# A change to a kernel

A Trainium2 kernel in Tile. Each change is traced through the code before it is run; then its result is given, and at the end why.

## The inputs

The reference program's inputs, by name, type and shape:

~~~text
L0_attn_x: float32 [4, 512, 256]
L0_attn_wq: float32 [2048, 256]
L0_attn_wk: float32 [512, 256]
L0_attn_wv: float32 [512, 256]
L0_attn_wo: float32 [256, 2048]
L0_attn_key_weights: float32 [16]
L0_ffn_router_w: float32 [256, 8]
L0_ffn_router_b: float32 [8]
L0_ffn_expert_w: float32 [8, 256, 256]
L0_ffn_expert_b: float32 [8, 256]
L0_ffn_proj_w: float32 [256, 256]
L0_ffn_proj_b: float32 [256]
L0_ffn_norm_w: float32 [256]
~~~

## The kernel

This version passes the check below.

~~~python
import math
from contextlib import ExitStack
import concourse.bass as bass
import concourse.tile as tile
from concourse import mybir
from concourse.masks import make_causal_mask, make_identity
from concourse._compat import with_exitstack
F32 = mybir.dt.float32
AF = mybir.ActivationFunctionType
ALU = mybir.AluOpType
AX = mybir.AxisListType
P = 128
B = 4
S = 512
D = 256
H = 16
KV = 4
G = H // KV
HD = 128
E = 8
NC = D // P
NT = S // P
HALF = HD // 2
BL = 32
NB = P // BL
LN_EPS = 1e-5
RMS_EPS = 1e-6
LOWEST = -3.0e38
@with_exitstack
def macaron_kernel(ctx: ExitStack, tc: tile.TileContext, x, wq, wk, wv, wo, key_weights, router_w, router_b,
                   expert_w, expert_b, proj_w, proj_b, norm_w, cos, sin, ramp, out):
    nc = tc.nc
    const = ctx.enter_context(tc.tile_pool(name="const", bufs=1))
    work = ctx.enter_context(tc.tile_pool(name="work", bufs=2))
    small = ctx.enter_context(tc.tile_pool(name="small", bufs=3))
    psum = ctx.enter_context(tc.tile_pool(name="psum", bufs=2, space=bass.MemoryType.PSUM))
    xs = [const.tile([P, NT, D], F32, tag=f"x{b}", name=f"x{b}") for b in range(B)]
    rw = const.tile([P, NC, E], F32, tag="rw", name="rw")
    rb = const.tile([P, E], F32, tag="rb", name="rb")
    rmp = const.tile([P, E], F32, tag="rmp", name="rmp")
    ew = const.tile([P, NC, E * D], F32, tag="ew", name="ew")
    eb = const.tile([P, E * D], F32, tag="eb", name="eb")
    pw = const.tile([P, NC, D], F32, tag="pw", name="pw")
    pb = const.tile([P, D], F32, tag="pb", name="pb")
    nw = const.tile([P, D], F32, tag="nw", name="nw")
    wq_sb = const.tile([P, NC, H * HD], F32, tag="wq", name="wq_sb")
    wk_sb = const.tile([P, NC, KV * HD], F32, tag="wk", name="wk_sb")
    wv_sb = const.tile([P, NC, KV * HD], F32, tag="wv", name="wv_sb")
    wo_sb = const.tile([P, H, D], F32, tag="wo", name="wo_sb")
    kws = const.tile([P, H], F32, tag="kws", name="kws")
    cos_sb = const.tile([P, S], F32, tag="cos", name="cos_sb")
    sin_sb = const.tile([P, S], F32, tag="sin", name="sin_sb")
    def load_x(b):
        nc.sync.dma_start(xs[b], x[b * S : (b + 1) * S, :].rearrange("(t p) d -> p t d", p=P))
    load_x(0)
    nc.scalar.dma_start(rw, router_w.rearrange("(c p) e -> p c e", p=P))
    nc.scalar.dma_start(rb, router_b.partition_broadcast(P))
    nc.scalar.dma_start(rmp, ramp.partition_broadcast(P))
    ew_v = ew.rearrange("p c (e f) -> p c e f", f=D)
    for j in range(4):
        for c in range(NC):
            nc.sync.dma_start(
                ew_v[:, c, 2 * j : 2 * j + 2, :],
                expert_w[2 * j : 2 * j + 2, c * P : (c + 1) * P, :].rearrange("e p f -> p e f"),
            )
    nc.scalar.dma_start(eb, expert_b.rearrange("e f -> (e f)").partition_broadcast(P))
    nc.scalar.dma_start(pw, proj_w.rearrange("(c p) f -> p c f", p=P))
    nc.scalar.dma_start(pb, proj_b.partition_broadcast(P))
    nc.scalar.dma_start(nw, norm_w.partition_broadcast(P))
    for b in range(1, B):
        load_x(b)
    nc.sync.dma_start(wk_sb, wk.rearrange("(c p) n -> p c n", p=P))
    nc.sync.dma_start(wv_sb, wv.rearrange("(c p) n -> p c n", p=P))
    nc.sync.dma_start(cos_sb, cos)
    nc.sync.dma_start(sin_sb, sin)
    nc.sync.dma_start(kws, key_weights.partition_broadcast(P))
    nc.sync.dma_start(wq_sb, wq.rearrange("(c p) n -> p c n", p=P))
    nc.sync.dma_start(wo_sb, wo)
    ident = const.tile([P, P], F32, tag="ident", name="ident")
    make_identity(nc, ident)
    mask = const.tile([P, S], F32, tag="mask", name="mask")
    nc.gpsimd.memset(mask[:, : S - P], 0.0)
    make_causal_mask(nc, mask[:, S - P :], mask_val=LOWEST)
    mhalf = const.tile([P, NT], F32, tag="mhalf", name="mhalf")
    nc.gpsimd.memset(mhalf, -0.5)
    nc.gpsimd.tensor_scalar_mul(nw, nw, 0.5)
    nc.gpsimd.tensor_scalar_mul(kws, kws, 1.0 / math.sqrt(HD))
    def layernorm(b, xn, who):
        mv = small.tile([P, NT, 2], F32, tag="mv", name=f"mv_{who}")
        rstd = small.tile([P, NT], F32, tag="rstd", name=f"rstd_{who}")
        for t in range(NT):
            st = small.tile([P, nc.vector.BN_STATS_DIM], F32, tag="st", name=f"st_{who}_{t}")
            nc.vector.bn_stats(st, xs[b][:, t, :])
            nc.vector.bn_aggr(mv[:, t, :], st)
        nc.gpsimd.tensor_scalar_add(rstd, mv[:, :, 1], LN_EPS)
        nc.gpsimd.tensor_tensor(rstd, rstd, mhalf, ALU.pow)
        for t in range(NT):
            nc.vector.tensor_scalar(
                xn[:, t, :], xs[b][:, t, :], mv[:, t, 0:1], rstd[:, t : t + 1], ALU.subtract, ALU.mult
            )
    def transposed(xn, who, tag, bufs):
        xnT = work.tile([P, NC, S], F32, tag=tag, name=f"xnT_{who}", bufs=bufs)
        for c in range(NC):
            pt = psum.tile([P, S], F32, tag="pt", name=f"ptx_{who}_{c}")
            for t in range(NT):
                nc.tensor.transpose(pt[:, t * P : (t + 1) * P], xn[:, t, c * P : (c + 1) * P], ident)
            nc.scalar.copy(xnT[:, c, :], pt)
        return xnT
    def ffn_route(f, b, within=False):
        who = f"f{f}_{b}"
        xn = work.tile([P, NT, D], F32, tag="xf", name=f"xn_{who}", bufs=1)
        layernorm(b, xn, who)
        xnT = transposed(xn, who, "xfT", 1)
        pl = psum.tile([P, NT, E], F32, tag="pj", name=f"pl_{who}")
        for t in range(NT):
            for c in range(NC):
                nc.tensor.matmul(
                    pl[:, t, :], xnT[:, c, t * P : (t + 1) * P], rw[:, c, :], start=(c == 0), stop=(c == NC - 1)
                )
        def st8(n):
            return small.tile([P, NT, E], F32, tag=n, name=f"{n}_{who}", bufs=1)
        def st1(n):
            return small.tile([P, NT], F32, tag=n, name=f"{n}_{who}", bufs=1)
        def wide(a):
            return a.unsqueeze(2).to_broadcast([P, NT, E])
        ramp_b = rmp.unsqueeze(1).to_broadcast([P, NT, E])
        def pick(values, n):
            top, last = st1(f"top{n}"), st1(f"last{n}")
            hit = st8(f"hit{n}")
            nc.vector.tensor_reduce(top, values, AX.X, ALU.max)
            nc.vector.tensor_tensor(hit, values, wide(top), ALU.is_equal)
            nc.vector.tensor_tensor(hit, hit, ramp_b, ALU.mult)
            nc.vector.tensor_reduce(last, hit, AX.X, ALU.max)
            nc.vector.tensor_tensor(hit, hit, wide(last), ALU.is_equal)
            return top, hit
        lg, rest, fw = st8("lg"), st8("rest"), st8("fw")
        nc.vector.tensor_tensor(lg, pl, rb.unsqueeze(1).to_broadcast([P, NT, E]), ALU.add)
        top1, hit1 = pick(lg, 1)
        nc.vector.scalar_tensor_tensor(rest, hit1, LOWEST, lg, ALU.mult, ALU.add)
        top2, hit2 = pick(rest, 2)
        e2, w1 = st1("e2"), st1("w1")
        nc.vector.tensor_tensor(e2, top2, top1, ALU.subtract)
        nc.scalar.activation(e2, e2, AF.Exp)
        nc.vector.tensor_scalar_add(w1, e2, 1.0)
        nc.vector.reciprocal(w1, w1)
        if within:
            nc.vector.tensor_scalar_mul(w1, w1, 0.5)
        nc.vector.tensor_tensor(e2, e2, w1, ALU.mult)
        nc.vector.tensor_tensor(hit1, hit1, wide(w1), ALU.mult)
        nc.vector.tensor_tensor(hit2, hit2, wide(e2), ALU.mult)
        nc.vector.tensor_tensor(fw, hit1, hit2, ALU.add)
        for t in range(NT):
            nc.gpsimd.tensor_tensor(xn[:, t, :], xn[:, t, :], pb, ALU.add)
        return xn, xnT, fw
    def ffn_experts(f, b, t, routed, within):
        _, xnT, fw = routed
        who = f"f{f}_{b}_{t}"
        acc = work.tile([P, D], F32, tag="acc", name=f"acc_{who}")
        for j in range(E // 2):
            ph = psum.tile(
                [P, 2 * D], F32, tag="pt" if within else "sc", name=f"ph_{who}_{j}", bufs=2 if within else 3
            )
            for c in range(NC):
                nc.tensor.matmul(
                    ph, xnT[:, c, t * P : (t + 1) * P], ew[:, c, 2 * j * D : (2 * j + 2) * D],
                    start=(c == 0), stop=(c == NC - 1),
                )
            h = work.tile([P, 2 * D], F32, tag="h", name=f"h_{who}_{j}")
            nc.vector.tensor_tensor(h, ph, eb[:, 2 * j * D : (2 * j + 2) * D], ALU.add)
            s = work.tile([P, 2 * D], F32, tag="tb", name=f"s_{who}_{j}", bufs=3)
            if within:
                nc.scalar.activation(s, h, AF.Tanh, scale=0.5)
                nc.vector.scalar_tensor_tensor(s, s, 1.0, h, ALU.add, ALU.mult)
            else:
                nc.scalar.activation(s, h, AF.Silu)
            for i in range(2):
                e = 2 * j + i
                if e == 0:
                    nc.vector.tensor_scalar_mul(acc, s[:, :D], fw[:, t, 0:1])
                else:
                    nc.vector.scalar_tensor_tensor(
                        acc, s[:, i * D : (i + 1) * D], fw[:, t, e : e + 1], acc, ALU.mult, ALU.add
                    )
        return acc
    def ffn_finish(f, b, t, routed, acc):
        xn, _, _ = routed
        who = f"f{f}_{b}_{t}"
        pt = psum.tile([P, NC, P], F32, tag="pt", name=f"ptc_{who}")
        for c in range(NC):
            nc.tensor.transpose(pt[:, c, :], acc[:, c * P : (c + 1) * P], ident)
        accT = work.tile([P, NC, P], F32, tag="accT", name=f"accT_{who}", bufs=1)
        nc.scalar.copy(accT, pt)
        po = psum.tile([P, D], F32, tag="pj", name=f"po_{who}")
        for c in range(NC):
            nc.tensor.matmul(po, accT[:, c, :], pw[:, c, :], start=(c == 0), stop=(c == NC - 1))
        y = xn[:, t, :]
        nc.vector.tensor_tensor(y, po, xn[:, t, :], ALU.add)
        sq = work.tile([P, 2 * D], F32, tag="h", name=f"sq_{who}")[:, :D]
        ms = small.tile([P, 1], F32, tag="ms", name=f"ms_{who}")
        nc.scalar.activation(sq, y, AF.Square, accum_out=ms)
        nc.gpsimd.tensor_scalar(ms, ms, 1.0 / D, RMS_EPS, ALU.mult, ALU.add)
        nc.gpsimd.tensor_tensor(ms, ms, mhalf[:, 0:1], ALU.pow)
        nc.vector.scalar_tensor_tensor(y, y, ms, nw, ALU.mult, ALU.mult)
        nc.gpsimd.tensor_tensor(xs[b][:, t, :], xs[b][:, t, :], y, ALU.add)
        if f == 1:
            r = b * S + t * P
            nc.sync.dma_start(out[r : r + P, :], xs[b][:, t, :])
    def rope(dst, ps, who, scale=None):
        tb = work.tile([P, S], F32, tag="tb", name=f"tb_{who}", bufs=3)
        lo, hi = slice(0, HALF), slice(HALF, HD)
        for o, i, table, t in ((slice(0, HD), slice(0, HD), cos_sb, dst), (lo, hi, sin_sb, tb), (hi, lo, sin_sb, tb)):
            if scale is None:
                nc.vector.tensor_tensor(t[o, :], ps[i, :], table[i, :], ALU.mult)
            else:
                nc.vector.scalar_tensor_tensor(t[o, :], ps[i, :], scale[i, :], table[i, :], ALU.mult, ALU.mult)
        nc.gpsimd.tensor_tensor(dst, dst, tb, ALU.add)
    def attn_prepare(b):
        who = f"a{b}"
        xn = work.tile([P, NT, D], F32, tag="xn", name=f"xn_{who}", bufs=1)
        layernorm(b, xn, who)
        xnT = transposed(xn, who, "xnT", 2)
        v = work.tile([P, NT, KV * HD], F32, tag="v", name=f"v_{who}")
        for t in range(NT):
            pv = psum.tile([P, KV * HD], F32, tag="pj", name=f"pv_{who}_{t}")
            for c in range(NC):
                nc.tensor.matmul(
                    pv, xnT[:, c, t * P : (t + 1) * P], wv_sb[:, c, :], start=(c == 0), stop=(c == NC - 1)
                )
            nc.scalar.copy(v[:, t, :], pv)
        return xnT, v
    def projected(xnT, w, h, who):
        ps = psum.tile([P, S], F32, tag="pj", name=f"pp_{who}")
        for c in range(NC):
            nc.tensor.matmul(
                ps, w[:, c, h * HD : (h + 1) * HD], xnT[:, c, :], start=(c == 0), stop=(c == NC - 1)
            )
        return ps
    def attn_k(b, kv, prep):
        kT = work.tile([P, S], F32, tag="kT", name=f"kT_{b}_{kv}")
        rope(kT, projected(prep[0], wk_sb, kv, f"k_{b}_{kv}"), f"k_{b}_{kv}")
        return kT
    def attn_q(b, h, prep):
        qT = work.tile([P, S], F32, tag="qT", name=f"qT_{b}_{h}", bufs=2 * G)
        rope(qT, projected(prep[0], wq_sb, h, f"q_{b}_{h}"), f"q_{b}_{h}", kws[:, h : h + 1])
        return qT
    def attn_scores(b, kv, ts, qs, kT):
        who = f"{b}_{kv}_{ts[0]}"
        run = sum(t + 1 for t in ts) * G * BL
        turned = work.tile([P, NB, NT * G * BL], F32, tag="turned", name=f"turned_{who}")
        first = 0
        for t in ts:
            n = (t + 1) * P
            nm = small.tile([P, G], F32, tag="nm", name=f"nm_{who}_{t}")
            sums = small.tile([P, G], F32, tag="sums", name=f"sums_{who}_{t}")
            place = turned[:, :, first * G * BL : (first + t + 1) * G * BL]
            prs = []
            for i in range(G):
                ps = psum.tile([P, S], F32, tag="sc", name=f"ps_{who}_{t}_{i}", bufs=3)
                nc.tensor.matmul(ps[:, :n], qs[i][:, t * P : n], kT[:, :n], start=True, stop=True)
                nc.vector.tensor_tensor_reduce(
                    out=ps[:, :n], in0=ps[:, :n], in1=mask[:, S - n :], scale=-1.0, scalar=-LOWEST,
                    op0=ALU.add, op1=ALU.min, accum_out=nm[:, i : i + 1],
                )
                pr = work.tile([P, S], F32, tag="pr", name=f"pr_{who}_{t}_{i}", bufs=5)
                nc.scalar.activation(
                    pr[:, :n], ps[:, :n], AF.Exp, bias=nm[:, i : i + 1], scale=-1.0, accum_out=sums[:, i : i + 1]
                )
                prs.append(pr)
            nc.vector.reciprocal(sums, sums)
            for i, pr in enumerate(prs):
                nc.scalar.mul(pr[:, :n], pr[:, :n], sums[:, i : i + 1])
                nc.vector.transpose(
                    place.rearrange("p c (j g q) -> p g j c q", g=G, q=BL)[:, i],
                    pr[:, :n].rearrange("p (j c k) -> p j c k", c=NB, k=BL),
                )
            first += t + 1
        prT = work.tile([P, NB, NT * G * BL], F32, tag="prT", name=f"prT_{who}")
        for a in range(NB):
            for c in range(NB):
                nc.sync.dma_start(
                    prT[c * BL : (c + 1) * BL, a, :run], turned[a * BL : (a + 1) * BL, c, :run]
                )
        return prT
    def attn_values(b, kv, ts, prT, v):
        oTs = []
        first = 0
        for t in ts:
            who = f"{b}_{kv}_{t}"
            po = psum.tile([P, G * P], F32, tag="po", name=f"pa_{who}", bufs=1)
            for j in range(t + 1):
                nc.tensor.matmul(
                    po.rearrange("p (a r) -> p a r", a=NB), v[:, j, kv * HD : (kv + 1) * HD],
                    prT[:, :, (first + j) * G * BL : (first + j + 1) * G * BL], start=(j == 0), stop=(j == t),
                )
            first += t + 1
            oT = work.tile([P, G, P], F32, tag="oT", name=f"oT_{who}")
            nc.scalar.copy(
                oT.rearrange("p g (a q) -> p g a q", a=NB), po.rearrange("p (a g q) -> p g a q", a=NB, g=G)
            )
            oTs.append((b, kv, t, oT))
        return oTs
    def attn_out(b, kv, t, oT):
        pw_ = psum.tile([P, D], F32, tag="pj", name=f"pw_{b}_{kv}_{t}")
        for i in range(G):
            nc.tensor.matmul(
                pw_, oT[:, i, :], wo_sb[:, kv * G + i, :], start=(i == 0), stop=(i == G - 1)
            )
        nc.vector.tensor_tensor(xs[b][:, t, :], pw_, xs[b][:, t, :], ALU.add)
    def ffn_steps(f, b, within):
        routed = ffn_route(f, b, within)
        yield
        late = None
        for t in range(NT):
            acc = ffn_experts(f, b, t, routed, within)
            if late is not None:
                ffn_finish(f, b, t - 1, routed, late)
            late = acc
            yield
        ffn_finish(f, b, NT - 1, routed, late)
        yield
    PARTS = ((0, 1), (2,), (3,))
    NU = KV * len(PARTS)
    groups = [(b, kv) for b in range(B) for kv in range(KV)]
    units = [(g, ts) for g in range(len(groups)) for ts in PARTS]
    prep, kTs, qTs = {}, {}, {}
    def project(g, heads):
        if g >= len(groups):
            return
        b, kv = groups[g]
        for i in heads:
            if i == 0:
                kTs[g] = attn_k(b, kv, prep[b])
            qTs[g, i] = attn_q(b, kv * G + i, prep[b])
    prTs = {}
    def score(n):
        if n < len(units):
            g, ts = units[n]
            prTs[n] = attn_scores(*groups[g], ts, [qTs[g, i] for i in range(G)], kTs[g])
    for _ in ffn_steps(0, 0, False):
        pass
    prep[0] = attn_prepare(0)
    project(0, range(G))
    score(0)
    project(1, (0,))
    score(1)
    waiting = []
    behind = []
    for n, (g, ts) in enumerate(units):
        b, kv = groups[g]
        u = n % NU
        if u == 0 and b + 1 < B:
            behind.append(ffn_steps(0, b + 1, True))
        if u == 1 and b > 0:
            behind.append(ffn_steps(1, b - 1, True))
        if u == NU // 2 + 1 and b + 1 < B:
            prep[b + 1] = attn_prepare(b + 1)
        part = PARTS.index(ts)
        project(g + (2 if part == 2 else 1), ((1, 2), (3,), (0,))[part])
        score(n + 2)
        for w in waiting:
            attn_out(*w)
        waiting = attn_values(b, kv, ts, prTs.pop(n), prep[b][1])
        while behind:
            try:
                next(behind[0])
                break
            except StopIteration:
                behind.pop(0)
    for w in waiting:
        attn_out(*w)
    for steps in behind:
        for _ in steps:
            pass
    for _ in ffn_steps(1, B - 1, False):
        pass
def kernel(**inputs):
    import numpy as np
    import concourse.bacc as bacc
    from concourse.bass_utils import run_bass_kernel_spmd
    def given(name):
        return np.asarray(inputs["L0_" + name])
    def rows(a):
        return np.ascontiguousarray(a.T)
    inv_freq = np.float32(1.0) / np.power(np.float32(10000.0), np.arange(HALF, dtype=np.float32) / np.float32(HALF))
    ang = inv_freq[:, None] * np.arange(S, dtype=np.float32)[None, :]
    cos, sin = np.cos(ang), np.sin(ang)
    arrays = {
        "x": np.ascontiguousarray(given("attn_x").reshape(B * S, D)),
        "wq": rows(given("attn_wq")),
        "wk": rows(given("attn_wk")),
        "wv": rows(given("attn_wv")),
        "wo": np.ascontiguousarray(given("attn_wo").T.reshape(H, HD, D).transpose(1, 0, 2)),
        "key_weights": given("attn_key_weights"),
        "router_w": given("ffn_router_w"),
        "router_b": given("ffn_router_b"),
        "expert_w": given("ffn_expert_w"),
        "expert_b": given("ffn_expert_b"),
        "proj_w": given("ffn_proj_w"),
        "proj_b": given("ffn_proj_b"),
        "norm_w": given("ffn_norm_w"),
        "cos": np.concatenate([cos, cos]).astype(np.float32),
        "sin": np.concatenate([sin, -sin]).astype(np.float32),
        "ramp": np.arange(E, 0, -1).astype(np.float32),
    }
    nc = bacc.Bacc("TRN2", target_bir_lowering=False, num_devices=1)
    args = [
        nc.dram_tensor(f"in_{name}_dram", a.shape, mybir.dt.from_np(a.dtype), kind="ExternalInput").ap()
        for name, a in arrays.items()
    ]
    out = nc.dram_tensor("out_0_dram", (B * S, D), F32, kind="ExternalOutput").ap()
    with tile.TileContext(nc) as tc:
        macaron_kernel(tc, *args, out)
    r = run_bass_kernel_spmd(nc, [{f"in_{name}_dram": a for name, a in arrays.items()}], core_ids=[0])
    return r.results[0]["out_0_dram"].reshape(B, S, D)
~~~

## The check

Each version is built for the chip and then run in the instruction-level simulator with its race detector on. The run must end, and the outputs must be finite and agree with the reference within bounds. A version can fail by a data race, a semaphore race, a deadlock, NaN or inf, wrong values, a read of memory that it has not written, or a refusal by the build. The simulator fills memory that was never written with NaN and refuses most reads of bytes that still belong to an earlier tile. Tile gives a tile its slot at its first write; tiles of one tag take their slots in the order in which the code first writes them, while other ready work may be reordered; a deadlock over slots is found when the kernel is built.

## Change 1, to the kernel above

~~~diff
--- before.py
+++ after.py
@@ -3,9 +3,10 @@
 import concourse.bass as bass
 import concourse.tile as tile
 from concourse import mybir
-from concourse.masks import make_causal_mask, make_identity
+from concourse.masks import make_causal_mask, make_identity, make_upper_triangular
 from concourse._compat import with_exitstack
 F32 = mybir.dt.float32
+I32 = mybir.dt.int32
 AF = mybir.ActivationFunctionType
 ALU = mybir.AluOpType
 AX = mybir.AxisListType
@@ -23,6 +24,10 @@
 HALF = HD // 2
 BL = 32
 NB = P // BL
+GB = B - 1
+NK = GB * NT
+SLOTS = 2 * NK + E - 1
+EH = E // 2
 LN_EPS = 1e-5
 RMS_EPS = 1e-6
 LOWEST = -3.0e38
@@ -34,12 +39,11 @@
     work = ctx.enter_context(tc.tile_pool(name="work", bufs=2))
     small = ctx.enter_context(tc.tile_pool(name="small", bufs=3))
     psum = ctx.enter_context(tc.tile_pool(name="psum", bufs=2, space=bass.MemoryType.PSUM))
+    dram = ctx.enter_context(tc.tile_pool(name="dram", bufs=1, space=bass.MemoryType.DRAM))
     xs = [const.tile([P, NT, D], F32, tag=f"x{b}", name=f"x{b}") for b in range(B)]
     rw = const.tile([P, NC, E], F32, tag="rw", name="rw")
     rb = const.tile([P, E], F32, tag="rb", name="rb")
     rmp = const.tile([P, E], F32, tag="rmp", name="rmp")
-    ew = const.tile([P, NC, E * D], F32, tag="ew", name="ew")
-    eb = const.tile([P, E * D], F32, tag="eb", name="eb")
     pw = const.tile([P, NC, D], F32, tag="pw", name="pw")
     pb = const.tile([P, D], F32, tag="pb", name="pb")
     nw = const.tile([P, D], F32, tag="nw", name="nw")
@@ -56,14 +60,21 @@
     nc.scalar.dma_start(rw, router_w.rearrange("(c p) e -> p c e", p=P))
     nc.scalar.dma_start(rb, router_b.partition_broadcast(P))
     nc.scalar.dma_start(rmp, ramp.partition_broadcast(P))
-    ew_v = ew.rearrange("p c (e f) -> p c e f", f=D)
-    for j in range(4):
-        for c in range(NC):
-            nc.sync.dma_start(
-                ew_v[:, c, 2 * j : 2 * j + 2, :],
-                expert_w[2 * j : 2 * j + 2, c * P : (c + 1) * P, :].rearrange("e p f -> p e f"),
-            )
-    nc.scalar.dma_start(eb, expert_b.rearrange("e f -> (e f)").partition_broadcast(P))
+    def experts(who, bias_queue):
+        ews = [work.tile([P, EH, NC, D], F32, tag="turned", name=f"ew_{who}_{i}") for i in range(2)]
+        eb = work.tile([P, E, D], F32, tag="prT", name=f"eb_{who}")
+        for j in range(4):
+            for c in range(NC):
+                e = 2 * j
+                nc.sync.dma_start(
+                    ews[e // EH][:, e % EH : e % EH + 2, c, :],
+                    expert_w[e : e + 2, c * P : (c + 1) * P, :].rearrange("e p f -> p e f"),
+                )
+        bias_queue.dma_start(
+            eb.rearrange("p e f -> p (e f)"), expert_b.rearrange("e f -> (e f)").partition_broadcast(P)
+        )
+        return ews, eb
+    dense = {0: experts(0, nc.scalar)}
     nc.scalar.dma_start(pw, proj_w.rearrange("(c p) f -> p c f", p=P))
     nc.scalar.dma_start(pb, proj_b.partition_broadcast(P))
     nc.scalar.dma_start(nw, norm_w.partition_broadcast(P))
@@ -76,6 +87,13 @@
     nc.sync.dma_start(kws, key_weights.partition_broadcast(P))
     nc.sync.dma_start(wq_sb, wq.rearrange("(c p) n -> p c n", p=P))
     nc.sync.dma_start(wo_sb, wo)
+    wb = dram.tile([E, P, NC + 1, D], F32, tag="wb", name="wb")
+    for i in range(2):
+        nc.sync.dma_start(
+            wb[i * EH : (i + 1) * EH, :, :NC, :].rearrange("e p c f -> p e (c f)"),
+            dense[0][0][i].rearrange("p e c f -> p e (c f)"),
+        )
+    nc.sync.dma_start(wb[:, :, NC, :].rearrange("e p f -> p e f"), dense[0][1])
     ident = const.tile([P, P], F32, tag="ident", name="ident")
     make_identity(nc, ident)
     mask = const.tile([P, S], F32, tag="mask", name="mask")
@@ -83,6 +101,21 @@
     make_causal_mask(nc, mask[:, S - P :], mask_val=LOWEST)
     mhalf = const.tile([P, NT], F32, tag="mhalf", name="mhalf")
     nc.gpsimd.memset(mhalf, -0.5)
+    before = const.tile([P, P], F32, tag="before", name="before")
+    make_upper_triangular(nc, before, val=1.0, diag=False)
+    ones = const.tile([P, P], F32, tag="ones", name="ones")
+    nc.gpsimd.memset(ones, 1.0)
+    tri = const.tile([P, E, E], F32, tag="tri", name="tri")
+    nc.gpsimd.memset(tri, 1.0)
+    nc.gpsimd.affine_select(
+        out=tri, in_=tri, compare_op=ALU.is_gt, fill=0.0, base=0, pattern=[[1, E], [-1, E]], channel_multiplier=0
+    )
+    count = const.tile([P, P], F32, tag="count", name="count")
+    nc.gpsimd.iota(count, pattern=[[1, P]], base=0, channel_multiplier=0, allow_small_or_imprecise_dtypes=True)
+    tens = const.tile([P, NK], F32, tag="tens", name="tens")
+    nc.gpsimd.iota(tens, pattern=[[P, NK]], base=0, channel_multiplier=0, allow_small_or_imprecise_dtypes=True)
+    token = const.tile([P, NK], F32, tag="token", name="token")
+    nc.gpsimd.iota(token, pattern=[[P, NK]], base=0, channel_multiplier=1, allow_small_or_imprecise_dtypes=True)
     nc.gpsimd.tensor_scalar_mul(nw, nw, 0.5)
     nc.gpsimd.tensor_scalar_mul(kws, kws, 1.0 / math.sqrt(HD))
     def layernorm(b, xn, who):
@@ -106,8 +139,9 @@
                 nc.tensor.transpose(pt[:, t * P : (t + 1) * P], xn[:, t, c * P : (c + 1) * P], ident)
             nc.scalar.copy(xnT[:, c, :], pt)
         return xnT
-    def ffn_route(f, b, within=False):
+    def ffn_route(f, b, group=None):
         who = f"f{f}_{b}"
+        k = NT * (b - group.first) if group else 0
         xn = work.tile([P, NT, D], F32, tag="xf", name=f"xn_{who}", bufs=1)
         layernorm(b, xn, who)
         xnT = transposed(xn, who, "xfT", 1)
@@ -126,14 +160,14 @@
         ramp_b = rmp.unsqueeze(1).to_broadcast([P, NT, E])
         def pick(values, n):
             top, last = st1(f"top{n}"), st1(f"last{n}")
-            hit = st8(f"hit{n}")
+            hit = group.hits[:, n - 1, k : k + NT, :] if group else st8(f"hit{n}")
             nc.vector.tensor_reduce(top, values, AX.X, ALU.max)
             nc.vector.tensor_tensor(hit, values, wide(top), ALU.is_equal)
             nc.vector.tensor_tensor(hit, hit, ramp_b, ALU.mult)
             nc.vector.tensor_reduce(last, hit, AX.X, ALU.max)
             nc.vector.tensor_tensor(hit, hit, wide(last), ALU.is_equal)
             return top, hit
-        lg, rest, fw = st8("lg"), st8("rest"), st8("fw")
+        lg, rest = st8("lg"), st8("rest")
         nc.vector.tensor_tensor(lg, pl, rb.unsqueeze(1).to_broadcast([P, NT, E]), ALU.add)
         top1, hit1 = pick(lg, 1)
         nc.vector.scalar_tensor_tensor(rest, hit1, LOWEST, lg, ALU.mult, ALU.add)
@@ -143,8 +177,17 @@
         nc.scalar.activation(e2, e2, AF.Exp)
         nc.vector.tensor_scalar_add(w1, e2, 1.0)
         nc.vector.reciprocal(w1, w1)
-        if within:
-            nc.vector.tensor_scalar_mul(w1, w1, 0.5)
+        if group:
+            nc.vector.tensor_scalar_mul(group.w[:, 0, k : k + NT], w1, 0.5)
+            nc.vector.tensor_tensor(group.w[:, 1, k : k + NT], e2, group.w[:, 0, k : k + NT], ALU.mult)
+            nc.vector.tensor_tensor(group.both[:, k : k + NT, :], hit1, hit2, ALU.add)
+            for i in range(k, k + NT):
+                nc.gpsimd.tensor_tensor(group.above[:, i + 1, :], group.above[:, i, :], group.both[:, i, :], ALU.add)
+            nc.sync.dma_start(
+                group.xn[k * P : (k + NT) * P, :].rearrange("(t p) d -> p t d", p=P), xn
+            )
+            return
+        fw = st8("fw")
         nc.vector.tensor_tensor(e2, e2, w1, ALU.mult)
         nc.vector.tensor_tensor(hit1, hit1, wide(w1), ALU.mult)
         nc.vector.tensor_tensor(hit2, hit2, wide(e2), ALU.mult)
@@ -152,38 +195,160 @@
         for t in range(NT):
             nc.gpsimd.tensor_tensor(xn[:, t, :], xn[:, t, :], pb, ALU.add)
         return xn, xnT, fw
-    def ffn_experts(f, b, t, routed, within):
+    def ffn_experts(f, b, t, routed, weights):
         _, xnT, fw = routed
+        ews, eb = weights
         who = f"f{f}_{b}_{t}"
-        acc = work.tile([P, D], F32, tag="acc", name=f"acc_{who}")
+        acc = work.tile([P, 2, D], F32, tag="ga", name=f"acc_{who}")[:, 0, :]
         for j in range(E // 2):
-            ph = psum.tile(
-                [P, 2 * D], F32, tag="pt" if within else "sc", name=f"ph_{who}_{j}", bufs=2 if within else 3
-            )
+            ph = psum.tile([P, 2, D], F32, tag="sc", name=f"ph_{who}_{j}", bufs=3)
+            i = 2 * j % EH
             for c in range(NC):
                 nc.tensor.matmul(
-                    ph, xnT[:, c, t * P : (t + 1) * P], ew[:, c, 2 * j * D : (2 * j + 2) * D],
+                    ph, xnT[:, c, t * P : (t + 1) * P], ews[2 * j // EH][:, i : i + 2, c, :],
                     start=(c == 0), stop=(c == NC - 1),
                 )
-            h = work.tile([P, 2 * D], F32, tag="h", name=f"h_{who}_{j}")
-            nc.vector.tensor_tensor(h, ph, eb[:, 2 * j * D : (2 * j + 2) * D], ALU.add)
-            s = work.tile([P, 2 * D], F32, tag="tb", name=f"s_{who}_{j}", bufs=3)
-            if within:
-                nc.scalar.activation(s, h, AF.Tanh, scale=0.5)
-                nc.vector.scalar_tensor_tensor(s, s, 1.0, h, ALU.add, ALU.mult)
-            else:
-                nc.scalar.activation(s, h, AF.Silu)
+            h = work.tile([P, 2, D], F32, tag="h", name=f"h_{who}_{j}")
+            nc.vector.tensor_tensor(h, ph, eb[:, 2 * j : 2 * j + 2, :], ALU.add)
+            s = work.tile([P, 2, D], F32, tag="tb", name=f"s_{who}_{j}", bufs=3)
+            nc.scalar.activation(s, h, AF.Silu)
             for i in range(2):
                 e = 2 * j + i
                 if e == 0:
-                    nc.vector.tensor_scalar_mul(acc, s[:, :D], fw[:, t, 0:1])
+                    nc.vector.tensor_scalar_mul(acc, s[:, i, :], fw[:, t, 0:1])
                 else:
-                    nc.vector.scalar_tensor_tensor(
-                        acc, s[:, i * D : (i + 1) * D], fw[:, t, e : e + 1], acc, ALU.mult, ALU.add
+                    nc.vector.scalar_tensor_tensor(acc, s[:, i, :], fw[:, t, e : e + 1], acc, ALU.mult, ALU.add)
+        return acc
+    class Group:
+        def __init__(self, f, first):
+            self.f, self.first = f, first
+            self.xn = dram.tile([NK * P, D], F32, tag=f"xn{f}", name=f"xn_dram{f}")
+            self.rows = dram.tile([SLOTS * P, D], F32, tag=f"rows{f}", name=f"rows{f}")
+            def kept(shape, n, dtype=F32):
+                return small.tile(shape, dtype, tag=n, name=f"{n}_{f}", bufs=1)
+            self.hits = kept([P, 2, NK, E], "hits")
+            self.both = kept([P, NK, E], "both")
+            self.above = kept([P, NK + 1, E], "above")
+            self.w = kept([P, 2, NK], "w")
+            self.slot = kept([P, 2, NK], "slot", I32)
+            self.source = kept([P, SLOTS], "source", I32)
+            self.expert = kept([1, SLOTS], "expert", I32)
+            nc.gpsimd.memset(self.above[:, 0, :], 0.0)
+    def ffn_slots(g):
+        f = g.f
+        def tmp(shape, n, dtype=F32):
+            return small.tile(shape, dtype, tag=n, name=f"{n}_{f}", bufs=1)
+        def wide(shape, n):
+            return work.tile(shape, F32, tag="pr", name=f"{n}_{f}", bufs=5)
+        rank = psum.tile([P, NK + 1, E], F32, tag="pj", name=f"rank_{f}")
+        nc.tensor.matmul(rank[:, :NK, :], ones, g.above[:, :NK, :], start=True, stop=False)
+        nc.tensor.matmul(rank[:, :NK, :], before, g.both, start=False, stop=True)
+        nc.tensor.matmul(rank[:, NK, :], ones, g.above[:, NK, :], start=True, stop=True)
+        more = wide([P, E, NK], "more")
+        nc.vector.tensor_tensor(
+            more, rank[:, NK, :].unsqueeze(2).to_broadcast([P, E, NK]),
+            tens.unsqueeze(1).to_broadcast([P, E, NK]), ALU.is_gt,
+        )
+        tiles, base = tmp([P, E], "tiles"), tmp([P, E], "base")
+        nc.vector.tensor_reduce(tiles, more, AX.X, ALU.add)
+        sums = wide([P, E, E], "lower")
+        nc.vector.tensor_tensor(sums, tiles.unsqueeze(1).to_broadcast([P, E, E]), tri, ALU.mult)
+        nc.vector.tensor_reduce(base, sums, AX.X, ALU.add)
+        pos = wide([P, NK, E], "pos")
+        nc.vector.scalar_tensor_tensor(
+            pos, base.unsqueeze(1).to_broadcast([P, NK, E]), float(P), rank[:, :NK, :], ALU.mult, ALU.add
+        )
+        sel = wide([P, 2, NK, E], "sel")
+        for i in range(2):
+            nc.vector.tensor_tensor(sel[:, i], g.hits[:, i], pos, ALU.mult)
+        slot = tmp([P, 2, NK], "slotf")
+        nc.vector.tensor_reduce(slot, sel, AX.X, ALU.add)
+        nc.vector.tensor_copy(g.slot, slot)
+        upto = wide([P, SLOTS, E], "upto")[0:1]
+        nc.vector.tensor_tensor(
+            upto, base[0:1, :].unsqueeze(1).to_broadcast([1, SLOTS, E]),
+            count[0:1, :SLOTS].unsqueeze(2).to_broadcast([1, SLOTS, E]), ALU.is_le,
+        )
+        number = tmp([P, SLOTS], "number")[0:1]
+        nc.vector.tensor_reduce(number, upto, AX.X, ALU.add)
+        nc.vector.tensor_scalar_add(g.expert, number, -1.0)
+        tile_i, place_i = tmp([P, 2, NK], "tilei", I32), tmp([P, 2, NK], "placei", I32)
+        nc.vector.tensor_single_scalar(tile_i, g.slot, 7, ALU.logical_shift_right)
+        nc.vector.tensor_single_scalar(place_i, g.slot, P - 1, ALU.bitwise_and)
+        tile_f, place_f = tmp([P, 2, NK], "tilef"), tmp([P, 2, NK], "placef")
+        nc.vector.tensor_copy(tile_f, tile_i)
+        nc.vector.tensor_copy(place_f, place_i)
+        source = psum.tile([P, SLOTS], F32, tag="pj", name=f"source_{f}")
+        for i in range(2):
+            inn = work.tile([P, NK, SLOTS], F32, tag="h", name=f"inn_{f}_{i}")
+            nc.vector.tensor_tensor(
+                inn, count[:, :SLOTS].unsqueeze(1).to_broadcast([P, NK, SLOTS]),
+                tile_f[:, i, :].unsqueeze(2).to_broadcast([P, NK, SLOTS]), ALU.is_equal,
+            )
+            nc.vector.tensor_tensor(inn, inn, token.unsqueeze(2).to_broadcast([P, NK, SLOTS]), ALU.mult)
+            for j in range(GB):
+                at = work.tile([P, NT, P], F32, tag="pr", name=f"at_{f}_{i}_{j}", bufs=5)
+                nc.vector.tensor_tensor(
+                    at, count.unsqueeze(1).to_broadcast([P, NT, P]),
+                    place_f[:, i, j * NT : (j + 1) * NT].unsqueeze(2).to_broadcast([P, NT, P]), ALU.is_equal,
+                )
+                for t in range(NT):
+                    k = j * NT + t
+                    nc.tensor.matmul(
+                        source, at[:, t, :], inn[:, k, :], start=(i == 0 and k == 0), stop=(i == 1 and k == NK - 1)
                     )
+        nc.vector.tensor_copy(g.source, source)
+    def ffn_slot_tiles(g, i):
+        who = f"{g.f}_{i}"
+        n = min(2, SLOTS - i)
+        wt = work.tile([P, 2, NC + 1, D], F32, tag="wt", name=f"wt_{who}")
+        xg = work.tile([P, 2, D], F32, tag="xg", name=f"xg_{who}")
+        for m in range(n):
+            e = nc.sync.value_load(g.expert[0:1, i + m : i + m + 1], min_val=0, max_val=E - 1)
+            nc.sync.dma_start(
+                wt[:, m : m + 1], wb[bass.DynSlice(e, 1)].rearrange("e p c f -> p e c f")
+            )
+            nc.gpsimd.indirect_dma_start(
+                xg[:, m, :], None, g.xn[:, :], bass.IndirectOffsetOnAxis(ap=g.source[:, i + m : i + m + 1], axis=0)
+            )
+        pt = psum.tile([P, 2, NC, P], F32, tag="pt", name=f"ptg_{who}")
+        for m in range(n):
+            for c in range(NC):
+                nc.tensor.transpose(pt[:, m, c, :], xg[:, m, c * P : (c + 1) * P], ident)
+        xT = work.tile([P, 2, NC, P], F32, tag="xT", name=f"xT_{who}", bufs=1)
+        nc.scalar.copy(xT[:, :n], pt[:, :n])
+        ph = psum.tile([P, 2, D], F32, tag="pt", name=f"phg_{who}")
+        for m in range(n):
+            for c in range(NC):
+                nc.tensor.matmul(ph[:, m, :], xT[:, m, c, :], wt[:, m, c, :], start=(c == 0), stop=(c == NC - 1))
+        h = work.tile([P, 2, D], F32, tag="h", name=f"hg_{who}")
+        nc.vector.tensor_tensor(h[:, :n], ph[:, :n], wt[:, :n, NC, :], ALU.add)
+        s = work.tile([P, 2, D], F32, tag="tb", name=f"sg_{who}", bufs=3)
+        nc.scalar.activation(s[:, :n], h[:, :n], AF.Tanh, scale=0.5)
+        nc.vector.scalar_tensor_tensor(s[:, :n], s[:, :n], 1.0, h[:, :n], ALU.add, ALU.mult)
+        nc.sync.dma_start(
+            g.rows[i * P : (i + n) * P, :].rearrange("(m p) d -> p m d", p=P), s[:, :n]
+        )
+    def ffn_residual(g, b):
+        k = NT * (b - g.first)
+        xn = work.tile([P, NT, D], F32, tag="xf", name=f"xr_{g.f}_{b}", bufs=1)
+        nc.sync.dma_start(xn, g.xn[k * P : (k + NT) * P, :].rearrange("(t p) d -> p t d", p=P))
+        for t in range(NT):
+            nc.gpsimd.tensor_tensor(xn[:, t, :], xn[:, t, :], pb, ALU.add)
+        return xn
+    def ffn_combine(g, b, t):
+        k = NT * (b - g.first) + t
+        who = f"{g.f}_{b}_{t}"
+        ga = work.tile([P, 2, D], F32, tag="ga", name=f"ga_{who}")
+        for i in range(2):
+            nc.gpsimd.indirect_dma_start(
+                ga[:, i, :], None, g.rows[:, :], bass.IndirectOffsetOnAxis(ap=g.slot[:, i, k : k + 1], axis=0)
+            )
+        acc = ga[:, 0, :]
+        nc.scalar.mul(acc, acc, g.w[:, 0, k : k + 1])
+        nc.vector.scalar_tensor_tensor(acc, ga[:, 1, :], g.w[:, 1, k : k + 1], acc, ALU.mult, ALU.add)
         return acc
-    def ffn_finish(f, b, t, routed, acc):
-        xn, _, _ = routed
+    def ffn_finish(f, b, t, xn, acc):
         who = f"f{f}_{b}_{t}"
         pt = psum.tile([P, NC, P], F32, tag="pt", name=f"ptc_{who}")
         for c in range(NC):
@@ -306,18 +471,28 @@
                 pw_, oT[:, i, :], wo_sb[:, kv * G + i, :], start=(i == 0), stop=(i == G - 1)
             )
         nc.vector.tensor_tensor(xs[b][:, t, :], pw_, xs[b][:, t, :], ALU.add)
-    def ffn_steps(f, b, within):
-        routed = ffn_route(f, b, within)
-        yield
+    def ffn_dense(f, b, weights, behind):
+        routed = ffn_route(f, b)
         late = None
         for t in range(NT):
-            acc = ffn_experts(f, b, t, routed, within)
+            acc = ffn_experts(f, b, t, routed, weights)
             if late is not None:
-                ffn_finish(f, b, t - 1, routed, late)
+                ffn_finish(f, b, t - 1, routed[0], late)
             late = acc
-            yield
-        ffn_finish(f, b, NT - 1, routed, late)
-        yield
+            behind(t)
+        ffn_finish(f, b, NT - 1, routed[0], late)
+    def ffn_finish_all(g, b):
+        xn = ffn_residual(g, b)
+        late = None
+        for t in range(NT):
+            acc = ffn_combine(g, b, t)
+            if late is not None:
+                ffn_finish(g.f, b, t - 1, xn, late)
+            late = acc
+        ffn_finish(g.f, b, NT - 1, xn, late)
+    def slot_tiles(g, first, pairs):
+        for i in range(first, first + pairs):
+            ffn_slot_tiles(g, 2 * i)
     PARTS = ((0, 1), (2,), (3,))
     NU = KV * len(PARTS)
     groups = [(b, kv) for b in range(B) for kv in range(KV)]
@@ -336,43 +511,53 @@
         if n < len(units):
             g, ts = units[n]
             prTs[n] = attn_scores(*groups[g], ts, [qTs[g, i] for i in range(G)], kTs[g])
-    for _ in ffn_steps(0, 0, False):
-        pass
+    one = Group(0, 1)
+    ffn_dense(0, 0, dense[0], lambda t: ffn_route(0, 1, one) if t == NT - 1 else None)
     prep[0] = attn_prepare(0)
     project(0, range(G))
     score(0)
     project(1, (0,))
     score(1)
+    two = Group(1, 0)
+    behind = {
+        0: lambda: (ffn_route(0, 2, one), ffn_route(0, 3, one)),
+        1: lambda: ffn_slots(one),
+        NU + 1: lambda: ffn_finish_all(one, 2),
+        NU + 4: lambda: ffn_finish_all(one, 3),
+        NU + 6: lambda: ffn_route(1, 0, two),
+        2 * NU + 6: lambda: ffn_route(1, 1, two),
+        3 * NU + 1: lambda: ffn_route(1, 2, two),
+        3 * NU + 2: lambda: ffn_slots(two),
+        3 * NU + 9: lambda: ffn_finish_all(two, 0),
+        3 * NU + 10: lambda: ffn_finish_all(two, 1),
+        3 * NU + 11: lambda: ffn_finish_all(two, 2),
+    }
+    for g, first, shares in ((one, 2, (3, 3, 3, 3, 4)), (two, 3 * NU + 3, (3, 3, 3, 3, 4))):
+        done = 0
+        for n, share in enumerate(shares):
+            behind[first + n] = lambda g=g, done=done, share=share: slot_tiles(g, done, share)
+            done += share
+    prepare_at = {NU - 5: 1, 2 * NU - 5: 2, 3 * NU - 5: 3}
     waiting = []
-    behind = []
     for n, (g, ts) in enumerate(units):
         b, kv = groups[g]
-        u = n % NU
-        if u == 0 and b + 1 < B:
-            behind.append(ffn_steps(0, b + 1, True))
-        if u == 1 and b > 0:
-            behind.append(ffn_steps(1, b - 1, True))
-        if u == NU // 2 + 1 and b + 1 < B:
-            prep[b + 1] = attn_prepare(b + 1)
+        if n in prepare_at:
+            nb = prepare_at[n]
+            if nb == 1:
+                ffn_finish_all(one, 1)
+            prep[nb] = attn_prepare(nb)
         part = PARTS.index(ts)
         project(g + (2 if part == 2 else 1), ((1, 2), (3,), (0,))[part])
         score(n + 2)
         for w in waiting:
             attn_out(*w)
         waiting = attn_values(b, kv, ts, prTs.pop(n), prep[b][1])
-        while behind:
-            try:
-                next(behind[0])
-                break
-            except StopIteration:
-                behind.pop(0)
+        if n in behind:
+            behind[n]()
+    dense[1] = experts(1, nc.sync)
     for w in waiting:
         attn_out(*w)
-    for steps in behind:
-        for _ in steps:
-            pass
-    for _ in ffn_steps(1, B - 1, False):
-        pass
+    ffn_dense(1, B - 1, dense[1], lambda t: None)
 def kernel(**inputs):
     import numpy as np
     import concourse.bacc as bacc
~~~

### Trace

1. Hunks in order.
- Imports and constants: NK=12, SLOTS=31, EH=4, GB=3.
- A DRAM pool is added. Constant tiles `ew` and `eb` go. `experts()` puts the weights into tags `turned` (2 tiles) and `prT` (1 tile).
- `wb` in DRAM is filled from those tiles. New constants are `before`, `ones`, `tri`, `count`, `tens` and `token`.
- `ffn_route` takes a group and writes hits, w, both, above and `group.xn`.
- `ffn_experts` now uses tags `ga`, `sc`, `h` and `tb`.
- New functions are `Group`, `ffn_slots` (tags `pj`, `pr`, `h`), `ffn_slot_tiles` (`wt`, `xg`, `pt`, `xT`, `h`, `tb`), `ffn_residual` (`xf`) and `ffn_combine` (`ga`).
- `ffn_steps` becomes `ffn_dense` with a `behind(t)` callback, plus `ffn_finish_all`. The main schedule becomes a dictionary.

2. Weights. For j=0..3, e=0,2,4,6 goes to tile e//4 at places 0,2,0,2, so every byte is loaded. `ews` holds 4·2·256=2048 floats, and `turned` holds 4·512=2048. `eb` is 8·256=2048, the same as `prT`. The `wb` views are [P,4,512] on both sides, and the bias views are [P,8,256]. The read `wt[:, m:m+1]` is [P,1,3,256] against one expert of `wb`. These shapes agree.

3. Slot arithmetic. `more` counts 128k < count for k=0..11, which is ceil(count/128), with count at most 1536. `tri[a,b]` is 1 where a>b, so `base` is an exclusive prefix. The tiles sum to at most floor((3072+8·127)/128)=31. `rank` is an exclusive rank: `above` over earlier tiles plus strict upper `before`. An unused place gets token 0, and an unused tile gets an expert between 0 and 7. The shares sum to 16 pairs; the last is i=30 with n=1, and its slices use :n.

4. PSUM flags. In `rank`, the third matmul has start=True on columns 96..103 after the first group has ended. The Trainium skill (PSUM page) says that `first_mm` clears bits and not data, so columns 0..95 survive. `source` starts at i=0,k=0 and stops at i=1,k=11, on one region. The banks are pt 2, pj 2, sc 3 and po 1, which makes 8.

5. SBUF space, in bytes with 32-byte rounding.
- Constants: xs+wq+wo 49152, small inputs 192 with kws, pw/pb/nw 4096, wk/wv 8192, cos/sin 4096, ident 512, mask 2048, mhalf 32, new 1920, total 70240.
- Work in KiB: xf4 xfT4 h4 tb6 accT1 xn4 xnT8 v16 kT4 qT16 turned16 prT16 pr10 oT4 ga4 wt12 xg4 xT2, which is 135 KiB or 138240 bytes.
- Small: old 1408, new 2688.
- The sum is 212576 against about 212800. It fits by about 200 bytes, a thin margin.

6. Does `two = Group(1, 0)` block? Its memset is the first write of a second `above` tile with bufs=1, while `one.above` is still used at n=0 and n=1. Those uses (additions in `ffn_route`, matmuls in `ffn_slots`) do not need `two`. They are other ready work that may go ahead. No new `above` tile stands between them, so the memset simply comes later.

7. Schedule dates. Group one: routes 2 and 3 at n=0, slots at 1, tiles at 2..6, finish of b=1 at 7, then `attn_prepare(1)`. Finish 2 is at 13 before prepare 2 at 19; finish 3 is at 16 before 31. Group two: routes at 18, 30 and 37, after the last `attn_out` of b=0,1,2 at 12, 24 and 36. Slots are at 38, tiles at 39..43, finishes at 45..47. `w` and `slot` of group one end at 16; group two rewrites `w` from 18 and `slot` at 38. All data is produced before its reads.

8. The callback in `ffn_dense(0, 0, dense[0], lambda t: ffn_route(0, 1, one) if t == NT - 1 else None)`.
- t=0: experts(0).
- t=1: experts(1), finish(0).
- t=2: experts(2), finish(1).
- t=3: experts(3), finish(2), then `behind(3)`, which is `ffn_route(0,1,one)`.
- Only after the loop comes `ffn_finish(f, b, NT - 1, routed[0], late)`.
Does the route need a slot that finish(3) still holds?

9. `ffn_route` opens with `work.tile([P, NT, D], F32, tag="xf", ..., bufs=1)`. The one slot of `xf` belongs to xn_f0_0. finish(3) runs `y = xn[:, t, :]` with t=3 and reads, writes and scales it, so xn_f0_0 is released only after finish(3). The first write of xn_f0_1, in `layernorm`, must therefore come after finish(3). By itself this would be a delay like that of step 6, if finish(3) could go ahead.

10. Can finish(3) go ahead? It first writes `pt = psum.tile([P, NC, P], F32, tag="pt", name=f"ptc_{who}")`. In code order, `transposed` in the route has already written two tiles of tag `pt`, ptx_f0_1_0 and ptx_f0_1_1. Tiles of one tag are first written in code order, so ptc_f0_0_3 follows both. The transposes into ptx_f0_1_* read xn_f0_1, which waits for the `xf` slot. The ring is xn_f0_1 → release of xn_f0_0 → finish(3) → ptc_f0_0_3 → ptx_f0_1_0 → xn_f0_1. The two buffers of `pt` do not help, because the order of first writes binds even with a free buffer. Tag `pj` gives a second ring: `pl_f0_1` stands before `po_f0_0_3`.

11. Does the old code contain such a ring? `score(n + 2)` writes a third `prT` before `attn_values(n)` releases the first. But `attn_values(n)` takes tag `po`, which no blocked instruction uses, and `oT`, freed by `attn_out` of the preceding unit. No `pt` or `pj` write ahead of `attn_values(n)` in code order waits on that prT. In the old `ffn_steps`, the last finish precedes the next route, so `xf` was free. The ring is new with the callback.

12. Later calls: at n=0 routes 2 and 3 follow one another, each ending in the DMA to `group.xn`, which releases `xf` without a later `pt` tile. `ffn_finish_all` completes its last finish before another `xf` tile. The ring occurs at the first dense block only.

13. Weighing. The routing arithmetic, DRAM data and PSUM flags hold; space is narrow but adds up. The ring of step 10 depends on no timing and stands at the first FFN block, so slot assignment should find no instruction able to proceed. The forecast is a deadlock reported at build; the residual doubt is whether the order within a tag is as strict as stated.

Verdict before the run: it deadlocks (chance of passing: 14 in 100).

### Result

The version deadlocked.

~~~text
DeadlockException: Deadlock detected!
Tile above_1_772 (needed by I-777, InstMemset from kernel.py::236) is waiting for a slot of tag 'above' of pool 'small' (bufs=1); all of that tag's slots are held by above_0_154.
Tile xn_f0_1_434 (needed by I-451, InstTensorScalarPtr from kernel.py::131) is waiting for a slot of tag 'xf' of pool 'work' (bufs=1); all of that tag's slots are held by xn_f0_0_160.
If the tiles on a line above must be live at the same time, raise bufs= for their tag or give some of them another tag.
  line 596, in kernel: with tile.TileContext(nc) as tc:
~~~

## Trying a fix

Step 10 found this ring. `xn_f0_1_434`, first written at I-451, waits for the one `xf` slot held by `xn_f0_0_160`, whose last finish stands behind the route in tags `pt` and `pj`. `above_1_772` waits for `above_0_154`, held by group one's stalled work: a consequence.

~~~diff
--- before.py
+++ after.py
@@ -513,5 +513,6 @@
             prTs[n] = attn_scores(*groups[g], ts, [qTs[g, i] for i in range(G)], kTs[g])
     one = Group(0, 1)
-    ffn_dense(0, 0, dense[0], lambda t: ffn_route(0, 1, one) if t == NT - 1 else None)
+    ffn_dense(0, 0, dense[0], lambda t: None)
+    ffn_route(0, 1, one)
     prep[0] = attn_prepare(0)
     project(0, range(G))
~~~

The last finish now takes its `pt` and `pj` tiles before the route's, so `xn_f0_0` can be released and the route follows. Group one's slots then release `above` for group two. Other tags show no ring, and the patch adds no bytes. What remains is what the deadlock hid: the integer slot arithmetic, the indirect gathers and the register-selected expert loads, none of which has yet run. Chance of passing: 80 in 100.

The patched version passed the check.

The run confirms that the patch cures the fault: slot assignment completes, `two = Group(1, 0)` keeps its early place, and values and races pass too. The patched version was not run on a chip. Given up is the place in code order of `ffn_route(0, 1, one)` ahead of the last finish of block 0. Both calls of `ffn_dense` now pass a callback that does nothing, so `behind(t)` could go.

## Why change 1 failed

The rule that decides is in the check's description: tiles of one tag are first written in code order, so a free second buffer of `pt` cannot be taken out of turn. In the kernel before the change, `ffn_steps(0, 0, False)` ran to its end, last finish included, before `attn_prepare(0)` or any other route began. That order let go of the single `xf` buffer and kept the last finish's `pt` and `pj` tiles ahead of later ones.

On a chip. The build stops while the instructions are being ordered, so no program exists and nothing reaches a chip.

The trace in hindsight. Steps 8 to 10 decided it, and they hold. The message confirms the `xf` wait and its holder but does not name the `pt` half of the ring; that half rests on the order rule, and the patched version, which only moves the route behind the last finish, bears it out. Step 6 called the `above` wait a mere delay. The message lists that wait, yet the patched version leaves the early `Group(1, 0)` in place and passes, so it was only stuck behind the ring. The space sum of step 5 recounts to 70240 + 138240 + 1408 + 2688 = 212576, about 200 below the limit of about 212800, and the patched version keeps those tiles and passes.

To carry over. When a call is moved into a loop ahead of the last stage of earlier work, list every tag both use: if the new call needs a slot of a tag whose slots are all held until that last stage is done, and a tile of another tag that this stage must still write comes in code order behind a tile of the new call that is computed from the awaited slot, the build deadlocks.
